# DLRM tower: id broadcast and the high/low table split rerouted through the PE, triangle packs padded, engine plans rewritten

A Trainium2 kernel in raw Bass, reviewed for correctness before it was run.

## The reference

~~~python
import numpy as np
import jax
import jax.numpy as jnp
def _softmax(x, axis=-1):
    return jax.nn.softmax(x, axis=axis)
def _gelu(x):
    return jax.nn.gelu(x, approximate=True)
def _silu(x):
    return jax.nn.silu(x)
def _sigmoid(x):
    return jax.nn.sigmoid(x)
def _layernorm(x, axis=-1, eps=1e-05):
    m = jnp.mean(x, axis=axis, keepdims=True)
    v = jnp.var(x, axis=axis, keepdims=True)
    return (x - m) / jnp.sqrt(v + eps)
def _scatter_add(tgt, idx, src, axis=0):
    return tgt.at[idx].add(src)
def _segment_sum(src, seg, n):
    return jax.ops.segment_sum(src, seg, n)
kernel_name = 'mk_dlrm_tower_d1_rec_r8_5defe3'
def setup_inputs(seed: int=0):
    np.random.seed(seed)
    _w = jnp.asarray
    def _rec_inputs():
        import jax
        import jax.numpy as jnp
        _tk = jax.random.key(seed)
        ids = jnp.stack([jax.random.randint(jax.random.fold_in(_tk, 200 + f), (512,), 0, v, jnp.int32) for f, v in enumerate([125000, 12500, 1000, 12500, 12500, 1000, 12500, 12500, 1250, 1000, 12500, 1000, 1250, 1000, 1250, 12500, 1250, 12500, 1000, 1250, 1000, 1250, 1000, 1000, 1250, 1250])], axis=1)
        tbl_0 = 0.05 * jax.random.normal(jax.random.fold_in(_tk, 500 + 0), (125000, 128), jnp.float32)
        tbl_1 = 0.05 * jax.random.normal(jax.random.fold_in(_tk, 500 + 1), (12500, 128), jnp.float32)
        tbl_2 = 0.05 * jax.random.normal(jax.random.fold_in(_tk, 500 + 2), (1000, 128), jnp.float32)
        tbl_3 = 0.05 * jax.random.normal(jax.random.fold_in(_tk, 500 + 3), (12500, 128), jnp.float32)
        tbl_4 = 0.05 * jax.random.normal(jax.random.fold_in(_tk, 500 + 4), (12500, 128), jnp.float32)
        tbl_5 = 0.05 * jax.random.normal(jax.random.fold_in(_tk, 500 + 5), (1000, 128), jnp.float32)
        tbl_6 = 0.05 * jax.random.normal(jax.random.fold_in(_tk, 500 + 6), (12500, 128), jnp.float32)
        tbl_7 = 0.05 * jax.random.normal(jax.random.fold_in(_tk, 500 + 7), (12500, 128), jnp.float32)
        tbl_8 = 0.05 * jax.random.normal(jax.random.fold_in(_tk, 500 + 8), (1250, 128), jnp.float32)
        tbl_9 = 0.05 * jax.random.normal(jax.random.fold_in(_tk, 500 + 9), (1000, 128), jnp.float32)
        tbl_10 = 0.05 * jax.random.normal(jax.random.fold_in(_tk, 500 + 10), (12500, 128), jnp.float32)
        tbl_11 = 0.05 * jax.random.normal(jax.random.fold_in(_tk, 500 + 11), (1000, 128), jnp.float32)
        tbl_12 = 0.05 * jax.random.normal(jax.random.fold_in(_tk, 500 + 12), (1250, 128), jnp.float32)
        tbl_13 = 0.05 * jax.random.normal(jax.random.fold_in(_tk, 500 + 13), (1000, 128), jnp.float32)
        tbl_14 = 0.05 * jax.random.normal(jax.random.fold_in(_tk, 500 + 14), (1250, 128), jnp.float32)
        tbl_15 = 0.05 * jax.random.normal(jax.random.fold_in(_tk, 500 + 15), (12500, 128), jnp.float32)
        tbl_16 = 0.05 * jax.random.normal(jax.random.fold_in(_tk, 500 + 16), (1250, 128), jnp.float32)
        tbl_17 = 0.05 * jax.random.normal(jax.random.fold_in(_tk, 500 + 17), (12500, 128), jnp.float32)
        tbl_18 = 0.05 * jax.random.normal(jax.random.fold_in(_tk, 500 + 18), (1000, 128), jnp.float32)
        tbl_19 = 0.05 * jax.random.normal(jax.random.fold_in(_tk, 500 + 19), (1250, 128), jnp.float32)
        tbl_20 = 0.05 * jax.random.normal(jax.random.fold_in(_tk, 500 + 20), (1000, 128), jnp.float32)
        tbl_21 = 0.05 * jax.random.normal(jax.random.fold_in(_tk, 500 + 21), (1250, 128), jnp.float32)
        tbl_22 = 0.05 * jax.random.normal(jax.random.fold_in(_tk, 500 + 22), (1000, 128), jnp.float32)
        tbl_23 = 0.05 * jax.random.normal(jax.random.fold_in(_tk, 500 + 23), (1000, 128), jnp.float32)
        tbl_24 = 0.05 * jax.random.normal(jax.random.fold_in(_tk, 500 + 24), (1250, 128), jnp.float32)
        tbl_25 = 0.05 * jax.random.normal(jax.random.fold_in(_tk, 500 + 25), (1250, 128), jnp.float32)
        _rk = jax.random.fold_in(_tk, 7)
        r_bottom_output = -0.000520686 + 1.00062 * jax.random.normal(jax.random.fold_in(_rk, 101), (512, 128), jnp.float32)
        W_top1 = 0.0456912 * jax.random.normal(jax.random.fold_in(_tk, 801), (479, 512), jnp.float32)
        W_top2 = 0.0441942 * jax.random.normal(jax.random.fold_in(_tk, 802), (512, 256), jnp.float32)
        W_top3 = 0.0625 * jax.random.normal(jax.random.fold_in(_tk, 803), (256, 1), jnp.float32)
        b_top1 = jnp.zeros((512,), jnp.float32)
        b_top2 = jnp.zeros((256,), jnp.float32)
        return (r_bottom_output, ids, tbl_0, tbl_1, tbl_2, tbl_3, tbl_4, tbl_5, tbl_6, tbl_7, tbl_8, tbl_9, tbl_10, tbl_11, tbl_12, tbl_13, tbl_14, tbl_15, tbl_16, tbl_17, tbl_18, tbl_19, tbl_20, tbl_21, tbl_22, tbl_23, tbl_24, tbl_25, W_top1, b_top1, W_top2, b_top2, W_top3)
    r_bottom_output, ids, tbl_0, tbl_1, tbl_2, tbl_3, tbl_4, tbl_5, tbl_6, tbl_7, tbl_8, tbl_9, tbl_10, tbl_11, tbl_12, tbl_13, tbl_14, tbl_15, tbl_16, tbl_17, tbl_18, tbl_19, tbl_20, tbl_21, tbl_22, tbl_23, tbl_24, tbl_25, W_top1, b_top1, W_top2, b_top2, W_top3 = _rec_inputs()
    def _L0_rec_setup():
        import jax, jax.numpy as jnp
        import numpy as np
        NUM_FEATURES = 27
        _TRIU_I, _TRIU_J = np.triu_indices(NUM_FEATURES, k=1)
        key = jax.random.key(seed)
        k1, k2 = jax.random.split(key)
        bottom_output = jax.random.normal(k1, (2048, 128), dtype=jnp.float32)
        embeddings = jax.random.normal(k2, (2048, 26, 128), dtype=jnp.float32)
        return {'bottom_output': bottom_output, 'embeddings': embeddings}
    _L0_rec_all = _L0_rec_setup()
    _L0_rec_in = {k: v for k, v in _L0_rec_all.items() if k in ()}
    del _L0_rec_all
    return {'r_bottom_output': r_bottom_output, 'ids': ids, 'tbl_0': tbl_0, 'tbl_1': tbl_1, 'tbl_2': tbl_2, 'tbl_3': tbl_3, 'tbl_4': tbl_4, 'tbl_5': tbl_5, 'tbl_6': tbl_6, 'tbl_7': tbl_7, 'tbl_8': tbl_8, 'tbl_9': tbl_9, 'tbl_10': tbl_10, 'tbl_11': tbl_11, 'tbl_12': tbl_12, 'tbl_13': tbl_13, 'tbl_14': tbl_14, 'tbl_15': tbl_15, 'tbl_16': tbl_16, 'tbl_17': tbl_17, 'tbl_18': tbl_18, 'tbl_19': tbl_19, 'tbl_20': tbl_20, 'tbl_21': tbl_21, 'tbl_22': tbl_22, 'tbl_23': tbl_23, 'tbl_24': tbl_24, 'tbl_25': tbl_25, 'W_top1': W_top1, 'b_top1': b_top1, 'W_top2': W_top2, 'b_top2': b_top2, 'W_top3': W_top3}
def reference(r_bottom_output, ids, tbl_0, tbl_1, tbl_2, tbl_3, tbl_4, tbl_5, tbl_6, tbl_7, tbl_8, tbl_9, tbl_10, tbl_11, tbl_12, tbl_13, tbl_14, tbl_15, tbl_16, tbl_17, tbl_18, tbl_19, tbl_20, tbl_21, tbl_22, tbl_23, tbl_24, tbl_25, W_top1, b_top1, W_top2, b_top2, W_top3):
    import jax
    import jax.numpy as jnp
    def _L0_rec_ref(bottom_output, embeddings):
        import jax, jax.numpy as jnp
        import numpy as np
        NUM_FEATURES = 27
        _TRIU_I, _TRIU_J = np.triu_indices(NUM_FEATURES, k=1)
        all_emb = jnp.concatenate([bottom_output[:, None, :], embeddings], axis=1)
        gram = jnp.einsum('bfd,bgd->bfg', all_emb, all_emb)
        return gram[:, _TRIU_I, _TRIU_J]
    e = jnp.stack([tbl_0[ids[:, 0]], tbl_1[ids[:, 1]], tbl_2[ids[:, 2]], tbl_3[ids[:, 3]], tbl_4[ids[:, 4]], tbl_5[ids[:, 5]], tbl_6[ids[:, 6]], tbl_7[ids[:, 7]], tbl_8[ids[:, 8]], tbl_9[ids[:, 9]], tbl_10[ids[:, 10]], tbl_11[ids[:, 11]], tbl_12[ids[:, 12]], tbl_13[ids[:, 13]], tbl_14[ids[:, 14]], tbl_15[ids[:, 15]], tbl_16[ids[:, 16]], tbl_17[ids[:, 17]], tbl_18[ids[:, 18]], tbl_19[ids[:, 19]], tbl_20[ids[:, 20]], tbl_21[ids[:, 21]], tbl_22[ids[:, 22]], tbl_23[ids[:, 23]], tbl_24[ids[:, 24]], tbl_25[ids[:, 25]]], axis=1)
    z = _L0_rec_ref(r_bottom_output, e)
    z = z.reshape(z.shape[0], -1)
    h = jnp.concatenate([z, r_bottom_output], axis=1)
    h = jnp.maximum(h @ W_top1 + b_top1, 0.0)
    h = jnp.maximum(h @ W_top2 + b_top2, 0.0)
    y = h @ W_top3
    return y
_drawn_inputs = setup_inputs
def setup_inputs(seed=0):
    import zlib
    import numpy as np
    out = dict(_drawn_inputs(seed))
    spreads = {'b_top1': (0.0, 0.1), 'b_top2': (0.0, 0.1)}
    factors = {}
    for name, (base, spread) in spreads.items():
        noise = np.random.default_rng([zlib.crc32(name.encode()), seed]).standard_normal(out[name].shape)
        drawn = base * np.exp(spread * noise) if base else spread * noise
        out[name] = jnp.asarray(drawn.astype(out[name].dtype))
    for name, factor in factors.items():
        out[name] = (out[name] * factor).astype(out[name].dtype)
    return out
~~~

## The kernel before

This version passed the check below.

~~~python
from contextlib import ExitStack
import concourse.bass as bass
from concourse import mybir
FP32 = mybir.dt.float32
FP32R = mybir.dt.float32r
INT32 = mybir.dt.int32
ALU = mybir.AluOpType
ACT = mybir.ActivationFunctionType
MORE = [24]
def feature_slots(small, first_half, F):
    looked_up = small + MORE
    return looked_up + [f for f in range(1, F) if f not in looked_up] + [0]
def triangle(F, CH):
    rows = [F - 1 - CH * m for m in range(F // CH)]
    return rows, [sum(rows[:m]) for m in range(len(rows))]
def dlrm_program(nc, bottom_t, ids, ids_t, tables, small, first_half, w1_pairs, w1_bottom, b1, W2, b2, W3, y_out):
    P = 128
    D, B = bottom_t.shape
    TABLES = len(tables)
    F = TABLES + 1
    TILES = B // P
    GS = 4
    GROUPS = P // GS
    FS = P // GS
    H1, H2 = W2.shape
    N1, N2 = H1 // P, H2 // P
    slots = feature_slots(small, first_half, F)
    slot_of = {f: s for s, f in enumerate(slots)}
    by_lookup = small + MORE
    LK = len(by_lookup)
    Q = 125
    NR = [tables[f - 1].shape[0] // Q for f in by_lookup]
    assert all(tables[f - 1].shape[0] == Q * n for f, n in zip(by_lookup, NR))
    MR = max(NR)
    KINDS = sorted(set(NR))
    EVEN = Q // 16 * 16
    WB, PB = 3, 3
    CHUNKS_A = [1, 1, 1, 1, 1, 1, 1, 1, 1]
    def chunks_a(q):
        return sum(CHUNKS_A[:q])
    def chunks_v(q):
        return sum(NR[:q]) - chunks_a(q)
    RA, RV = 3, 12
    RI = 3
    TU = 4
    bounds = list(range(LK, F - 1, TU)) + [F - 1]
    units = list(zip(bounds[:-1], bounds[1:]))
    U = len(units)
    FU = 10
    GB = 4
    GU = 2 * GB
    NG = GROUPS // GU
    last = TILES - 1
    CH = 3
    rows, first_row = triangle(F, CH)
    KZ = sum(rows)
    PACKS = len(rows)
    WEIGHTS = 6
    POOL_PACKS, ACT_PACKS = 3, 3
    def steps(text):
        return [(w[0], int(w[1:] or 0)) for w in text.split()]
    PE_PLAN = steps("""s0 t0 s1 s2 t1 s3 t2 s4 t3 t4 s5 t5 s6 t6 s7 t7 s8 t8 t9 g0 g1 t10 g2 g3 t11 g4 g5 g6 t12 g7 a0 t13
        a1 t14 a2 a3 g8 g9 t15 g10 g11 b0 t16 b1 c0 a4 a5 t17 a6 a7 b2 b3 t18 c1 t19 a8 a9 g12 g13 g14 g15
        a10 a11 b4 b5 c2 a12 a13 a14 a15 b6 b7 c3""")
    ACT_PLAN = steps("""o2 h0 o1 h1 h2 e0 y0 o1 h3 e1 h4 o1 e2 y1 h5 o1 e3 y2 h6 e4 y3 y4 h7 k0 e5 y5 h8 o3 e6 y6 e7 y7 e8
        y8 y9 z0 z1 y10 z2 z3 y11 z4 z5 z6 y12 z7 a0 y13 y14 a1 z8 z9 y15 z10 z11 b0 y16 c0 a2 y17 a3 b1 y18
        y19 a4 z12 z13 z14 z15 p a5 b2 c2 a6 a7 b3""")
    DVE_PLAN = steps("""o10 l0 o4 l1 o4 l2 o8 l3 o3 l4 o7 l5 o8 l6 o7 l7 o3 l8 o9 z0 z1 z2 z3 z4 z5 z6 z7 a0 a1 z8 z9 z10
        z11 b0 a2 a3 b1 c1 a4 z12 z13 z14 z15 a5 b2 a6 a7 b3 c3""")
    SP_PLAN = steps("""d0 w0 d1 w1 d2 w2 d3 w3 k d4 w4 d5 w5 d6 w6 d7 w7 d8 w8 m p0 p1 p2 p3""")
    EARLY = sum(kind == "t" for kind, _ in PE_PLAN[:PE_PLAN.index(("g", 0))])
    fills = [({"s": "e", "t": "y"}[kind], n) for kind, n in PE_PLAN if kind == "s" or kind == "t" and n >= EARLY]
    copies = {"act": [x for x in ACT_PLAN if x[0] in "eyk"], "dve": [x for x in DVE_PLAN if x[0] in "eyk"]}
    def copier(x):
        return "act" if x in copies["act"] else "dve"
    def copied(x):
        return copies[copier(x)].index(x) + 1
    def in_order(plan, kind):
        return [n for k, n in plan if k == kind]
    assert in_order(PE_PLAN, "s") == list(range(LK))
    assert in_order(PE_PLAN, "t") == list(range(U * TILES))
    assert in_order(PE_PLAN, "g") == list(range(NG * TILES))
    assert in_order(PE_PLAN, "a") == list(range(N1 * TILES))
    assert sum(in_order(ACT_PLAN, "o")) == chunks_a(LK) and sum(in_order(DVE_PLAN, "o")) == chunks_v(LK)
    ctx = ExitStack()
    with ctx:
        def sb(name, shape, dt=FP32):
            return ctx.enter_context(nc.sbuf_tensor(name, shape, dt))
        def pb(name, shape):
            return ctx.enter_context(nc.psum_tensor(name, shape, FP32))
        def sem(name):
            return ctx.enter_context(nc.semaphore(name))
        idx = sb("idx", [P, TILES, TABLES], INT32)
        ident = sb("ident", [P, P])
        row_int = sb("row_int", [P, len(KINDS), MR], INT32)
        row = sb("row", [P, len(KINDS), MR])
        minus_row = sb("minus_row", [P, len(KINDS), MR])
        feat = sb("feat", [P, FU, TU, D])
        whole = sb("whole", [Q, WB, MR, D])
        hi = sb("hi", [Q, PB, MR, D], FP32R)
        lo = sb("lo", [Q, PB, MR, D], FP32R)
        ids_all = sb("ids_all", [P, RI, B], INT32)
        distance = sb("distance", [Q, B])
        onehot_a = sb("onehot_a", [Q, RA, B], FP32R)
        onehot_v = sb("onehot_v", [Q, RV, B], FP32R)
        featT = sb("featT", [D, TILES, GROUPS, GS, FS])
        bottomT = sb("bottomT", [D, B])
        z = sb("z", [FS * TILES, F, P])
        zT = sb("zT", [P, TILES, CH, P])
        w1z = sb("w1z", [KZ, CH, H1])
        w1b = sb("w1b", [D, H1])
        w2 = sb("w2", [P, N1, H2])
        w3 = sb("w3", [P, N2])
        b1c = sb("b1c", [P, N1])
        b2c = sb("b2c", [P, N2])
        h1 = sb("h1", [P, N1, P])
        h2 = sb("h2", [P, N2, P])
        y = sb("y", [1, B])
        psX = [pb(f"psX{i}", [P, TU, P]) for i in range(2)]
        psG = [pb(f"psG{i}", [P, 2, 512]) for i in range(2)]
        psL = [pb(f"psL{i}", [P, 4, P]) for i in range(2)]
        idx_in = sem("idx_in")
        bottom_in = sem("bottom_in")
        rows_in = [sem(f"rows_in_{k}") for k in range(U * TILES)]
        whole_in = [sem(f"whole_in_{i}") for i in range(WB)]
        ids_in = [sem(f"ids_in_{i}") for i in range(RI)]
        weights_in = sem("weights_in")
        ident_zeroed = sem("ident_zeroed")
        ident_made = sem("ident_made")
        row_numbered = sem("row_numbered")
        row_made = sem("row_made")
        minus_row_made = sem("minus_row_made")
        pads_zeroed = sem("pads_zeroed")
        hi_made = sem("hi_made")
        lo_made = sem("lo_made")
        distance_made = sem("distance_made")
        onehot_a_made = sem("onehot_a_made")
        onehot_v_made = sem("onehot_v_made")
        onehot_a_used = sem("onehot_a_used")
        onehot_v_used = sem("onehot_v_used")
        units_transposed = sem("units_transposed")
        fcopied_a = sem("fcopied_a")
        fcopied_v = sem("fcopied_v")
        gram_done = sem("gram_done")
        zcopied_a = sem("zcopied_a")
        zcopied_v = sem("zcopied_v")
        packed = [sem(f"packed_{t}") for t in range(TILES)]
        packed_by_pool = sem("packed_by_pool")
        packed_by_act = sem("packed_by_act")
        l1_done = sem("l1_done")
        h1_a = sem("h1_a")
        h1_v = sem("h1_v")
        l2_done = sem("l2_done")
        h2_a = sem("h2_a")
        h2_v = sem("h2_v")
        l3_done = sem("l3_done")
        y_made = sem("y_made")
        y_out_done = sem("y_out_done")
        fcopied = {"act": fcopied_a, "dve": fcopied_v}
        block = ctx.enter_context(nc.Block())
        def samples(t):
            return featT[:, t].rearrange("d g s f -> d s g f")
        def slot(s):
            return featT[:, :, :, :, s].rearrange("d t g s -> d t s g")
        def gram_block(n, s):
            v = psG[n % 2][FS * s:FS * s + F - 1, :, 0:GB * GS * F]
            return v.rearrange("i k (g s j) -> i s j k g", g=GB, s=GS)[:, s]
        def z_block(n, s):
            b0 = GROUPS * s + GU * (n % NG)
            return z[FS * (n // NG):FS * (n // NG) + F - 1, :, b0:b0 + GU].rearrange("i j (k g) -> i j k g", k=2)
        def transposed(k):
            if k < EARLY:
                return psG[k % 4 // 2][:, k % 2, :].rearrange("d (f b) -> d f b", f=TU)
            return psX[fills.index(("y", k)) % 2]
        def pack(eng, t, m, done):
            eng.dma_start(zT[first_row[m]:first_row[m] + rows[m], t, :, :],
                          z[FS * t + CH * m:FS * t + F - 1, CH * m:CH * m + CH, :]).then_inc(done, 16)
        @block.sync
        def _(sp):
            def load_ids(q):
                if q >= RI:
                    if chunks_a(q - RI + 1):
                        sp.wait_ge(onehot_a_made, chunks_a(q - RI + 1))
                    sp.wait_ge(onehot_v_made, chunks_v(q - RI + 1))
                f = by_lookup[q]
                sp.dma_start(ids_all[:, q % RI], ids_t[f - 1:f].to_broadcast([P, B])).then_inc(ids_in[q % RI], 16)
            def load_table(q):
                if q >= WB:
                    sp.wait_ge(lo_made, q - WB + 1)
                table = tables[by_lookup[q] - 1].rearrange("(q r) d -> q r d", r=NR[q])
                sp.dma_start(whole[0:EVEN, q % WB, 0:NR[q]], table[0:EVEN]).then_inc(whole_in[q % WB], 16)
                sp.dma_start(whole[EVEN:Q, q % WB, 0:NR[q]], table[EVEN:Q]).then_inc(whole_in[q % WB], 16)
            WEIGHT_LOADS = [
                (w1z[:], w1_pairs.rearrange("(c p) n -> p c n", c=CH)),
                (w1b[:], w1_bottom),
                (w2[:], W2.rearrange("(k p) n -> p k n", p=P)),
                (w3[:], W3.rearrange("(k p) o -> p (k o)", p=P)),
                (b1c[:], b1.rearrange("(k p) -> p k", p=P)),
                (b2c[:], b2.rearrange("(k p) -> p k", p=P)),
            ]
            def load_weights():
                with nc.allow_non_contiguous_dma(reason="a bias or a weight column over partitions"):
                    for dst, src in WEIGHT_LOADS:
                        sp.dma_start(dst, src).then_inc(weights_in, 16)
            def pack_tile(t):
                sp.wait_ge(zcopied_a, 2 * NG * (t + 1))
                sp.wait_ge(zcopied_v, 2 * NG * (t + 1))
                for m in range(POOL_PACKS + ACT_PACKS if t == last else 0, PACKS):
                    pack(sp, t, m, packed[t])
            sp.dma_start(idx[:], ids.rearrange("(t p) f -> p t f", p=P)).then_inc(idx_in, 16)
            for kind, n in SP_PLAN:
                if kind == "d":
                    load_ids(n)
                elif kind == "w":
                    load_table(n)
                elif kind == "k":
                    sp.dma_start(bottomT[:], bottom_t).then_inc(bottom_in, 16)
                elif kind == "m":
                    load_weights()
                elif kind == "p":
                    pack_tile(n)
            sp.wait_ge(y_made, TILES)
            sp.dma_start(y_out.rearrange("b o -> o b"), y[0:1, :]).then_inc(y_out_done, 16)
            sp.wait_ge(y_out_done, 16)
        @block.gpsimd
        def _(pool):
            nc.gpsimd.memset(ident[:], 0.0).then_inc(ident_zeroed, 1)
            for i, n in enumerate(KINDS):
                nc.gpsimd.iota(row_int[:, i], pattern=[[1, MR]], base=0, channel_multiplier=n).then_inc(row_numbered, 1)
            pool.wait_ge(ident_zeroed, 1)
            nc.gpsimd.affine_select(out=ident[:], in_=ident[:], compare_op=ALU.not_equal, fill=1.0, base=0,
                                    pattern=[[-1, P]], channel_multiplier=1).then_inc(ident_made, 1)
            pool.wait_ge(idx_in, 16)
            for k in range(U * TILES):
                t, u = divmod(k, U)
                if k >= FU:
                    pool.wait_ge(units_transposed, k - FU + 1)
                a, b = units[u]
                for i, f in enumerate(slots[a:b]):
                    nc.gpsimd.indirect_dma_start(
                        feat[:, k % FU, i, :], None, tables[f - 1],
                        bass.IndirectOffsetOnAxis(idx[:, t, f - 1:f], 0)).then_inc(rows_in[k], 16)
            pool.wait_ge(zcopied_a, 2 * NG * TILES)
            pool.wait_ge(zcopied_v, 2 * NG * TILES)
            for m in range(POOL_PACKS):
                pack(pool, last, m, packed_by_pool)
        @block.tensor
        def _(pe):
            def bank_free(n):
                if n >= 2:
                    former = fills[n - 2]
                    pe.wait_ge(fcopied[copier(former)], copied(former))
            def look_up(q):
                n = fills.index(("e", q))
                bank_free(n)
                out = psX[n % 2][:].rearrange("d f b -> d (f b)")
                pe.wait_ge(hi_made, q + 1)
                pe.wait_ge(lo_made, q + 1)
                ca = CHUNKS_A[q]
                for r in range(NR[q]):
                    if r < ca:
                        c = chunks_a(q) + r
                        onehot, made, used = onehot_a[:, c % RA, :], onehot_a_made, onehot_a_used
                    else:
                        c = chunks_v(q) + r - ca
                        onehot, made, used = onehot_v[:, c % RV, :], onehot_v_made, onehot_v_used
                    pe.wait_ge(made, c + 1)
                    nc.tensor.matmul(out, hi[:, q % PB, r, :], onehot, start=(r == 0), stop=False)
                    nc.tensor.matmul(out, lo[:, q % PB, r, :], onehot, start=False, stop=(r == NR[q] - 1)
                                     ).then_inc(used, 1)
            def transpose(k):
                a, b = units[k % U]
                if k < EARLY:
                    if k >= 4:
                        pe.wait_ge(fcopied[copier(("y", k - 4))], copied(("y", k - 4)))
                else:
                    bank_free(fills.index(("y", k)))
                if k == 0:
                    pe.wait_ge(ident_made, 1)
                pe.wait_ge(rows_in[k], 16 * (b - a))
                for i in range(b - a):
                    done = nc.tensor.transpose(transposed(k)[:, i, :], feat[:, k % FU, i, :], ident[:])
                done.then_inc(units_transposed, 1)
            def tile_written(t):
                needed = [("y", U * t + u) for u in range(U)] + [("k", 0)] + [("e", q) for q in range(LK)]
                for engine in ("act", "dve"):
                    counts = [copied(x) for x in needed if copier(x) == engine]
                    if counts:
                        pe.wait_ge(fcopied[engine], max(counts))
            def gram(n):
                t, v = divmod(n, NG)
                if v == 0:
                    tile_written(t)
                if n == 0:
                    pe.wait_ge(pads_zeroed, 1)
                    for k in range(max(EARLY - 4, 0), EARLY):
                        pe.wait_ge(fcopied[copier(("y", k))], copied(("y", k)))
                if n >= 2:
                    pe.wait_ge(zcopied_a, 2 * (n - 1))
                    pe.wait_ge(zcopied_v, 2 * (n - 1))
                for g in range(GU):
                    four = featT[:, t, GU * v + g]
                    later = four.rearrange("d s f -> d (s f)")[:, 1:FS * (GS - 1) + F]
                    done = nc.tensor.matmul(psG[n % 2][0:FS * (GS - 1) + F - 1, g // GB, (g % GB) * GS * F:(g % GB + 1) * GS * F],
                                            later, four[:, :, 0:F], start=True, stop=True)
                done.then_inc(gram_done, 1)
            h1_read = (h1_a, h1_v)
            h2_made = (h2_a, h2_v)
            def layer_1(n):
                t, o = divmod(n, N1)
                if n == 0:
                    pe.wait_ge(weights_in, 16 * WEIGHTS)
                    pe.wait_ge(bottom_in, 16)
                bank = (o + t) % 2
                if o == 1 and t >= 1:
                    pe.wait_ge(y_made, t)
                if o >= 2:
                    pe.wait_ge(h1_read[bank], 2 * t + o // 2)
                out = psL[bank][:, o // 2, :]
                nc.tensor.matmul(out, w1b[:, P * o:P * (o + 1)], bottomT[:, P * t:P * (t + 1)],
                                 start=True, stop=False)
                if o == 0:
                    others = POOL_PACKS + ACT_PACKS if t == last else 0
                    pe.wait_ge(packed[t], 16 * (PACKS - others))
                    if t == last and POOL_PACKS:
                        pe.wait_ge(packed_by_pool, 16 * POOL_PACKS)
                    if t == last and ACT_PACKS:
                        pe.wait_ge(packed_by_act, 16 * ACT_PACKS)
                for c in range(CH):
                    done = nc.tensor.matmul(out, w1z[:, c, P * o:P * (o + 1)], zT[0:KZ, t, c, :],
                                            start=False, stop=(c == CH - 1))
                done.then_inc(l1_done, 1)
            def layer_2(n):
                t, o = divmod(n, N2)
                first, second = (h1_a, h1_v) if t % 2 == 0 else (h1_v, h1_a)
                if o == 0:
                    pe.wait_ge(first, 2 * (t + 1))
                for c in range(N1):
                    if (o, c) == (0, 1):
                        pe.wait_ge(second, 2 * t + 1)
                    elif (o, c) == (0, N1 - 1):
                        pe.wait_ge(second, 2 * (t + 1))
                    done = nc.tensor.matmul(psL[(o + t) % 2][:, 2, :], w2[:, c, P * o:P * (o + 1)],
                                            h1[:, c, :], start=(c == 0), stop=(c == N1 - 1))
                done.then_inc(l2_done, 1)
            def layer_3(t):
                for c in range(N2):
                    pe.wait_ge(h2_made[(c + t) % 2], t + 1)
                    done = nc.tensor.matmul(psL[t % 2][0:1, 3, :], w3[:, c:c + 1], h2[:, c, :],
                                            start=(c == 0), stop=(c == N2 - 1))
                done.then_inc(l3_done, 1)
            for kind, n in PE_PLAN:
                if kind == "s":
                    look_up(n)
                elif kind == "t":
                    transpose(n)
                elif kind == "g":
                    gram(n)
                elif kind == "a":
                    layer_1(n)
                elif kind == "b":
                    layer_2(n)
                elif kind == "c":
                    layer_3(n)
        def copy_table(eng, eng_copy, q):
            n = fills.index(("e", q))
            eng.wait_ge(onehot_v_used, chunks_v(q + 1))
            return eng_copy(slot(q), psX[n % 2][:].rearrange("d t (s g) -> d t s g", s=GS))
        def copy_unit(eng, eng_copy, k):
            a, b = units[k % U]
            eng.wait_ge(units_transposed, k + 1)
            return eng_copy(samples(k // U)[:, :, :, a:b], transposed(k)[:, 0:b - a, :].rearrange("d f (s g) -> d s g f", s=GS))
        def copy_bottom(eng, eng_copy):
            eng.wait_ge(bottom_in, 16)
            return eng_copy(slot(slot_of[0]), bottomT[:].rearrange("d (t s g) -> d t s g", t=TILES, s=GS))
        @block.scalar
        def _(act):
            def act_copy(out, in_):
                return nc.scalar.activation(out, in_, ACT.Copy)
            def split_high(q):
                act.wait_ge(whole_in[q % WB], 32 * (q // WB + 1))
                if q >= PB:
                    act.wait_ge(onehot_v_used, chunks_v(q - PB + 1))
                nc.scalar.activation(hi[:, q % PB, 0:NR[q]], whole[:, q % WB, 0:NR[q]], ACT.Copy).then_inc(hi_made, 1)
            def make_onehot(k):
                q = next(i for i in range(LK) if chunks_a(i + 1) > k)
                r = k - chunks_a(q)
                act.wait_ge(ids_in[q % RI], 16 * (q // RI + 1))
                if k:
                    act.wait_ge(onehot_a_made, k)
                nc.scalar.activation(distance[:], ids_all[0:Q, q % RI], ACT.Abs,
                                     bias=minus_row[0:Q, KINDS.index(NR[q]), r:r + 1]).then_inc(distance_made, 1)
                act.wait_ge(distance_made, k + 1)
                if k >= RA:
                    act.wait_ge(onehot_a_used, k - RA + 1)
                nc.scalar.activation(onehot_a[:, k % RA, :], distance[:], ACT.Relu, bias=1.0,
                                     scale=-1.0).then_inc(onehot_a_made, 1)
            def copy_gram(n):
                act.wait_ge(gram_done, n + 1)
                for s in (0, 1):
                    nc.scalar.activation(z_block(n, s), gram_block(n, s), ACT.Copy).then_inc(zcopied_a, 1)
            def layer_1(n):
                t, i = divmod(n, N1 // 2)
                o = t % 2 + 2 * i
                if n == 0:
                    act.wait_ge(weights_in, 16 * WEIGHTS)
                act.wait_ge(l1_done, N1 * t + o + 1)
                nc.scalar.activation(h1[:, o, :], psL[0][:, o // 2, :], ACT.Relu,
                                     bias=b1c[:, o:o + 1]).then_inc(h1_a, 1)
            def layer_2(t):
                o = t % 2
                act.wait_ge(l2_done, N2 * t + o + 1)
                nc.scalar.activation(h2[:, o, :], psL[0][:, 2, :], ACT.Relu, bias=b2c[:, o:o + 1]).then_inc(h2_a, 1)
            def layer_3(t):
                act.wait_ge(l3_done, t + 1)
                nc.scalar.activation(y[0:1, P * t:P * (t + 1)], psL[0][0:1, 3, :], ACT.Copy).then_inc(y_made, 1)
            def pack_last():
                act.wait_ge(zcopied_a, 2 * NG * TILES)
                act.wait_ge(zcopied_v, 2 * NG * TILES)
                for m in range(POOL_PACKS, POOL_PACKS + ACT_PACKS):
                    pack(act, last, m, packed_by_act)
            act.wait_ge(row_numbered, len(KINDS))
            nc.scalar.activation(minus_row[:], row_int[:], ACT.Copy, scale=-1.0).then_inc(minus_row_made, 1)
            act.wait_ge(minus_row_made, 1)
            onehots = 0
            for kind, n in ACT_PLAN:
                if kind == "h":
                    split_high(n)
                elif kind == "o":
                    for _ in range(n):
                        make_onehot(onehots)
                        onehots += 1
                elif kind == "p":
                    pack_last()
                elif kind == "e":
                    copy_table(act, act_copy, n).then_inc(fcopied_a, 1)
                elif kind == "y":
                    copy_unit(act, act_copy, n).then_inc(fcopied_a, 1)
                elif kind == "k":
                    copy_bottom(act, act_copy).then_inc(fcopied_a, 1)
                elif kind == "z":
                    copy_gram(n)
                elif kind == "a":
                    layer_1(n)
                elif kind == "b":
                    layer_2(n)
                elif kind == "c":
                    layer_3(n)
        @block.vector
        def _(dve):
            def split_low(q):
                dve.wait_ge(hi_made, q + 1)
                nc.vector.tensor_tensor(lo[:, q % PB, 0:NR[q]], whole[:, q % WB, 0:NR[q]], hi[:, q % PB, 0:NR[q]],
                                        ALU.subtract).then_inc(lo_made, 1)
            def make_onehot(k):
                q = next(i for i in range(LK) if chunks_v(i + 1) > k)
                r = CHUNKS_A[q] + k - chunks_v(q)
                dve.wait_ge(ids_in[q % RI], 16 * (q // RI + 1))
                if k >= RV:
                    dve.wait_ge(onehot_v_used, k - RV + 1)
                nc.vector.tensor_scalar(onehot_v[:, k % RV, :], ids_all[0:Q, q % RI], row[0:Q, KINDS.index(NR[q]), r:r + 1],
                                        None, ALU.is_equal).then_inc(onehot_v_made, 1)
            def copy_gram(n):
                dve.wait_ge(gram_done, n + 1)
                for s in (2, 3):
                    nc.vector.tensor_copy(z_block(n, s), gram_block(n, s)).then_inc(zcopied_v, 1)
            def layer_1(n):
                t, i = divmod(n, N1 // 2)
                o = 1 - t % 2 + 2 * i
                if n == 0:
                    dve.wait_ge(weights_in, 16 * WEIGHTS)
                dve.wait_ge(l1_done, N1 * t + o + 1)
                nc.vector.tensor_scalar(h1[:, o, :], psL[1][:, o // 2, :], b1c[:, o:o + 1], 0.0,
                                        ALU.add, ALU.max).then_inc(h1_v, 1)
            def layer_2(t):
                o = 1 - t % 2
                dve.wait_ge(l2_done, N2 * t + o + 1)
                nc.vector.tensor_scalar(h2[:, o, :], psL[1][:, 2, :], b2c[:, o:o + 1], 0.0,
                                        ALU.add, ALU.max).then_inc(h2_v, 1)
            def layer_3(t):
                dve.wait_ge(l3_done, t + 1)
                nc.vector.tensor_copy(y[0:1, P * t:P * (t + 1)], psL[1][0:1, 3, :]).then_inc(y_made, 1)
            dve.wait_ge(row_numbered, len(KINDS))
            nc.vector.tensor_copy(row[:], row_int[:]).then_inc(row_made, 1)
            dve.wait_ge(row_made, 1)
            nc.vector.memset(featT[:, :, :, :, F:FS], 0.0).then_inc(pads_zeroed, 1)
            onehots = 0
            for kind, n in DVE_PLAN:
                if kind == "l":
                    split_low(n)
                elif kind == "o":
                    for _ in range(n):
                        make_onehot(onehots)
                        onehots += 1
                elif kind == "e":
                    copy_table(dve, nc.vector.tensor_copy, n).then_inc(fcopied_v, 1)
                elif kind == "y":
                    copy_unit(dve, nc.vector.tensor_copy, n).then_inc(fcopied_v, 1)
                elif kind == "k":
                    copy_bottom(dve, nc.vector.tensor_copy).then_inc(fcopied_v, 1)
                elif kind == "z":
                    copy_gram(n)
                elif kind == "a":
                    layer_1(n)
                elif kind == "b":
                    layer_2(n)
                elif kind == "c":
                    layer_3(n)
def kernel(**inputs):
    import numpy as _np
    import concourse.bacc as _bacc
    from concourse import mybir as _mybir
    from concourse.bass_utils import run_bass_kernel_spmd as _run
    nc = _bacc.Bacc("TRN2", target_bir_lowering=False, num_devices=1)
    F = 1 + inputs["ids"].shape[1]
    table_names = [f"tbl_{i}" for i in range(F - 1)]
    small = [f for f in range(1, F) if inputs[table_names[f - 1]].shape[0] == 1000][:8]
    first_half = 7
    W1 = _np.asarray(inputs["W_top1"])
    slots, CH = feature_slots(small, first_half, F), 3
    rows, first_row = triangle(F, CH)
    w1_pairs = _np.zeros((CH, sum(rows), W1.shape[1]), W1.dtype)
    for i in range(F):
        for j in range(i + 1, F):
            f, g = sorted((slots[i], slots[j]))
            pair = f * (F - 1) - f * (f - 1) // 2 + g - f - 1
            w1_pairs[i % CH, first_row[i // CH] + j - (CH * (i // CH) + 1)] = W1[pair]
    laid_out = {
        "bottom_t": _np.asarray(inputs["r_bottom_output"]).T,
        "ids": inputs["ids"],
        "ids_t": _np.asarray(inputs["ids"]).T,
        "w1_pairs": w1_pairs.reshape(-1, W1.shape[1]),
        "w1_bottom": W1[F * (F - 1) // 2:],
        "b1": inputs["b_top1"], "W2": inputs["W_top2"], "b2": inputs["b_top2"], "W3": inputs["W_top3"],
        **{name: inputs[name] for name in table_names},
    }
    arrays, args = {}, {}
    for name, value in laid_out.items():
        a = _np.ascontiguousarray(value)
        arrays[f"in_{name}"] = a
        args[name] = nc.dram_tensor(f"in_{name}", a.shape, _mybir.dt.from_np(a.dtype), kind="ExternalInput").ap()
    y = nc.dram_tensor("out_y", (inputs["ids"].shape[0], 1), _mybir.dt.float32, kind="ExternalOutput").ap()
    dlrm_program(nc, args["bottom_t"], args["ids"], args["ids_t"], [args[n] for n in table_names], small, first_half,
                 args["w1_pairs"], args["w1_bottom"], args["b1"], args["W2"], args["b2"], args["W3"], y)
    r = _run(nc, [arrays], core_ids=[0])
    return r.results[0]["out_y"]
~~~

## The change

The looked-up ids are loaded once as 26 rows. The PE spreads each row over 128 partitions with a broadcast identity column, and ScalarE subtracts each partition's first table row, which replaces nine broadcast DMAs. The rounded high half of each table is copied into PSUM by an identity matmul, so VectorE's subtraction has only one SBUF input. Two packs of the pair triangle gain a zero-weighted row so that their DMAs divide over more engines, and the per-engine plans are rewritten around the new steps.

~~~diff
--- before.py
+++ after.py
@@ -11,8 +11,9 @@
     looked_up = small + MORE
     return looked_up + [f for f in range(1, F) if f not in looked_up] + [0]
 def triangle(F, CH):
     rows = [F - 1 - CH * m for m in range(F // CH)]
+    rows = [n + 1 if n in (23, 17) else n for n in rows]
     return rows, [sum(rows[:m]) for m in range(len(rows))]
 def dlrm_program(nc, bottom_t, ids, ids_t, tables, small, first_half, w1_pairs, w1_bottom, b1, W2, b2, W3, y_out):
     P = 128
     D, B = bottom_t.shape
@@ -58,17 +59,17 @@
     WEIGHTS = 6
     POOL_PACKS, ACT_PACKS = 3, 3
     def steps(text):
         return [(w[0], int(w[1:] or 0)) for w in text.split()]
-    PE_PLAN = steps("""s0 t0 s1 s2 t1 s3 t2 s4 t3 t4 s5 t5 s6 t6 s7 t7 s8 t8 t9 g0 g1 t10 g2 g3 t11 g4 g5 g6 t12 g7 a0 t13
-        a1 t14 a2 a3 g8 g9 t15 g10 g11 b0 t16 b1 c0 a4 a5 t17 a6 a7 b2 b3 t18 c1 t19 a8 a9 g12 g13 g14 g15
-        a10 a11 b4 b5 c2 a12 a13 a14 a15 b6 b7 c3""")
-    ACT_PLAN = steps("""o2 h0 o1 h1 h2 e0 y0 o1 h3 e1 h4 o1 e2 y1 h5 o1 e3 y2 h6 e4 y3 y4 h7 k0 e5 y5 h8 o3 e6 y6 e7 y7 e8
-        y8 y9 z0 z1 y10 z2 z3 y11 z4 z5 z6 y12 z7 a0 y13 y14 a1 z8 z9 y15 z10 z11 b0 y16 c0 a2 y17 a3 b1 y18
-        y19 a4 z12 z13 z14 z15 p a5 b2 c2 a6 a7 b3""")
-    DVE_PLAN = steps("""o10 l0 o4 l1 o4 l2 o8 l3 o3 l4 o7 l5 o8 l6 o7 l7 o3 l8 o9 z0 z1 z2 z3 z4 z5 z6 z7 a0 a1 z8 z9 z10
-        z11 b0 a2 a3 b1 c1 a4 z12 z13 z14 z15 a5 b2 a6 a7 b3 c3""")
-    SP_PLAN = steps("""d0 w0 d1 w1 d2 w2 d3 w3 k d4 w4 d5 w5 d6 w6 d7 w7 d8 w8 m p0 p1 p2 p3""")
+    PE_PLAN = steps("""i0 i1 i2 i3 i4 x0 i5 x1 s0 i6 x2 t0 s1 i7 x3 t1 s2 i8 x4 t2 s3 x5 t3 s4 x6 t4 s5 x7 t5 s6 x8 t6 s7
+        s8 t7 t8 t9 g0 g1 g2 t10 g3 g4 t11 g5 g6 g7 t12 a0 a1 t13 t14 a2 a3 g8 g9 t15 g10 g11 b0 t16 b1 c0
+        a4 a5 t17 a6 a7 b2 b3 t18 t19 c1 a8 g12 g13 g14 g15 a9 a10 a11 b4 b5 c2 a12 a13 a14 a15 b6 b7 c3""")
+    ACT_PLAN = steps("""i0 i1 o1 i2 h0 i3 h1 o1 h2 o1 i4 k0 e0 y0 h3 i5 o1 e1 y1 h4 i6 o1 e2 h5 y2 o1 i7 e3 h6 y3 i8 o1 e4
+        y4 h7 o1 e5 h8 y5 o1 e6 y6 e7 e8 y7 y8 y9 z0 z1 z2 y10 z3 z4 y11 z5 z6 z7 y12 a0 y13 y14 a1 z8 z9
+        y15 z10 z11 b0 y16 c0 a2 y17 a3 b1 y18 y19 a4 z12 z13 z14 z15 p a5 b2 c2 a6 a7 b3""")
+    DVE_PLAN = steps("""o12 l0 l1 o7 l2 o7 l3 o7 l4 o7 l5 o7 l6 o7 l7 o7 l8 o2 z0 z1 z2 z3 z4 z5 z6 z7 a0 a1 z8 z9 z10 z11
+        b0 a2 a3 b1 c1 z12 z13 z14 z15 a4 a5 b2 a6 a7 b3 c3""")
+    SP_PLAN = steps("""w0 w1 w2 w3 k w4 w5 w6 w7 w8 m p0 p1 p2 p3""")
     EARLY = sum(kind == "t" for kind, _ in PE_PLAN[:PE_PLAN.index(("g", 0))])
     fills = [({"s": "e", "t": "y"}[kind], n) for kind, n in PE_PLAN if kind == "s" or kind == "t" and n >= EARLY]
     copies = {"act": [x for x in ACT_PLAN if x[0] in "eyk"], "dve": [x for x in DVE_PLAN if x[0] in "eyk"]}
     def copier(x):
@@ -91,16 +92,20 @@
         def sem(name):
             return ctx.enter_context(nc.semaphore(name))
         idx = sb("idx", [P, TILES, TABLES], INT32)
         ident = sb("ident", [P, P])
-        row_int = sb("row_int", [P, len(KINDS), MR], INT32)
-        row = sb("row", [P, len(KINDS), MR])
-        minus_row = sb("minus_row", [P, len(KINDS), MR])
+        ident_r = sb("ident_r", [P, P], FP32R)
+        first_int = sb("first_int", [P, len(KINDS)], INT32)
+        minus_first = sb("minus_first", [P, len(KINDS)])
+        count_int = sb("count_int", [P, MR], INT32)
+        minus_count = sb("minus_count", [P, MR])
         feat = sb("feat", [P, FU, TU, D])
         whole = sb("whole", [Q, WB, MR, D])
         hi = sb("hi", [Q, PB, MR, D], FP32R)
         lo = sb("lo", [Q, PB, MR, D], FP32R)
-        ids_all = sb("ids_all", [P, RI, B], INT32)
+        ids_rows = sb("ids_rows", [TABLES, B], INT32)
+        ids_r = sb("ids_r", [TABLES, B], FP32R)
+        ids_rel = sb("ids_rel", [P, RI, B])
         distance = sb("distance", [Q, B])
         onehot_a = sb("onehot_a", [Q, RA, B], FP32R)
         onehot_v = sb("onehot_v", [Q, RV, B], FP32R)
         featT = sb("featT", [D, TILES, GROUPS, GS, FS])
@@ -122,17 +127,22 @@
         idx_in = sem("idx_in")
         bottom_in = sem("bottom_in")
         rows_in = [sem(f"rows_in_{k}") for k in range(U * TILES)]
         whole_in = [sem(f"whole_in_{i}") for i in range(WB)]
-        ids_in = [sem(f"ids_in_{i}") for i in range(RI)]
+        ids_in = sem("ids_in")
+        ids_rounded = sem("ids_rounded")
+        ids_spread = sem("ids_spread")
+        ids_rel_made = sem("ids_rel_made")
         weights_in = sem("weights_in")
         ident_zeroed = sem("ident_zeroed")
         ident_made = sem("ident_made")
-        row_numbered = sem("row_numbered")
-        row_made = sem("row_made")
-        minus_row_made = sem("minus_row_made")
+        ident_r_made = sem("ident_r_made")
+        numbered = sem("numbered")
+        minus_first_made = sem("minus_first_made")
+        minus_count_made = sem("minus_count_made")
         pads_zeroed = sem("pads_zeroed")
         hi_made = sem("hi_made")
+        hi_copied = sem("hi_copied")
         lo_made = sem("lo_made")
         distance_made = sem("distance_made")
         onehot_a_made = sem("onehot_a_made")
         onehot_v_made = sem("onehot_v_made")
@@ -162,29 +172,22 @@
             return featT[:, t].rearrange("d g s f -> d s g f")
         def slot(s):
             return featT[:, :, :, :, s].rearrange("d t g s -> d t s g")
         def gram_block(n, s):
-            v = psG[n % 2][FS * s:FS * s + F - 1, :, 0:GB * GS * F]
+            v = psG[n % 2][FS * s:FS * s + F, :, 0:GB * GS * F]
             return v.rearrange("i k (g s j) -> i s j k g", g=GB, s=GS)[:, s]
         def z_block(n, s):
             b0 = GROUPS * s + GU * (n % NG)
-            return z[FS * (n // NG):FS * (n // NG) + F - 1, :, b0:b0 + GU].rearrange("i j (k g) -> i j k g", k=2)
+            return z[FS * (n // NG):FS * (n // NG) + F, :, b0:b0 + GU].rearrange("i j (k g) -> i j k g", k=2)
         def transposed(k):
             if k < EARLY:
-                return psG[k % 4 // 2][:, k % 2, :].rearrange("d (f b) -> d f b", f=TU)
+                return psG[0][:, k % 2, :].rearrange("d (f b) -> d f b", f=TU)
             return psX[fills.index(("y", k)) % 2]
         def pack(eng, t, m, done):
             eng.dma_start(zT[first_row[m]:first_row[m] + rows[m], t, :, :],
-                          z[FS * t + CH * m:FS * t + F - 1, CH * m:CH * m + CH, :]).then_inc(done, 16)
+                          z[FS * t + CH * m:FS * t + CH * m + rows[m], CH * m:CH * m + CH, :]).then_inc(done, 16)
         @block.sync
         def _(sp):
-            def load_ids(q):
-                if q >= RI:
-                    if chunks_a(q - RI + 1):
-                        sp.wait_ge(onehot_a_made, chunks_a(q - RI + 1))
-                    sp.wait_ge(onehot_v_made, chunks_v(q - RI + 1))
-                f = by_lookup[q]
-                sp.dma_start(ids_all[:, q % RI], ids_t[f - 1:f].to_broadcast([P, B])).then_inc(ids_in[q % RI], 16)
             def load_table(q):
                 if q >= WB:
                     sp.wait_ge(lo_made, q - WB + 1)
                 table = tables[by_lookup[q] - 1].rearrange("(q r) d -> q r d", r=NR[q])
@@ -207,12 +210,11 @@
                 sp.wait_ge(zcopied_v, 2 * NG * (t + 1))
                 for m in range(POOL_PACKS + ACT_PACKS if t == last else 0, PACKS):
                     pack(sp, t, m, packed[t])
             sp.dma_start(idx[:], ids.rearrange("(t p) f -> p t f", p=P)).then_inc(idx_in, 16)
+            sp.dma_start(ids_rows[:], ids_t).then_inc(ids_in, 16)
             for kind, n in SP_PLAN:
-                if kind == "d":
-                    load_ids(n)
-                elif kind == "w":
+                if kind == "w":
                     load_table(n)
                 elif kind == "k":
                     sp.dma_start(bottomT[:], bottom_t).then_inc(bottom_in, 16)
                 elif kind == "m":
@@ -225,9 +227,10 @@
         @block.gpsimd
         def _(pool):
             nc.gpsimd.memset(ident[:], 0.0).then_inc(ident_zeroed, 1)
             for i, n in enumerate(KINDS):
-                nc.gpsimd.iota(row_int[:, i], pattern=[[1, MR]], base=0, channel_multiplier=n).then_inc(row_numbered, 1)
+                nc.gpsimd.iota(first_int[:, i:i + 1], pattern=[[0, 1]], base=0, channel_multiplier=n).then_inc(numbered, 1)
+            nc.gpsimd.iota(count_int[:], pattern=[[1, MR]], base=0, channel_multiplier=0).then_inc(numbered, 1)
             pool.wait_ge(ident_zeroed, 1)
             nc.gpsimd.affine_select(out=ident[:], in_=ident[:], compare_op=ALU.not_equal, fill=1.0, base=0,
                                     pattern=[[-1, P]], channel_multiplier=1).then_inc(ident_made, 1)
             pool.wait_ge(idx_in, 16)
@@ -249,8 +252,29 @@
             def bank_free(n):
                 if n >= 2:
                     former = fills[n - 2]
                     pe.wait_ge(fcopied[copier(former)], copied(former))
+            def spread_ids(q):
+                f = by_lookup[q]
+                if q == 0:
+                    pe.wait_ge(ids_rounded, 1)
+                    pe.wait_ge(ident_r_made, 1)
+                if q >= 2:
+                    pe.wait_ge(ids_rel_made, q - 1)
+                nc.tensor.matmul(psL[q % 2][:].rearrange("p o b -> p (o b)"),
+                                 ident_r[0:TABLES, f - 1:f].to_broadcast([TABLES, P]), ids_r[:],
+                                 start=True, stop=True).then_inc(ids_spread, 1)
+            def copy_high(q):
+                pe.wait_ge(hi_made, q + 1)
+                if q:
+                    pe.wait_ge(lo_made, q)
+                if q == 0:
+                    pe.wait_ge(ident_r_made, 1)
+                for i in range(2):
+                    done = nc.tensor.matmul(psG[1][0:Q, i, 0:NR[q] // 2 * D], ident_r[0:Q, 0:Q],
+                                            hi[:, q % PB, NR[q] // 2 * i:NR[q] // 2 * (i + 1), :].rearrange("q r d -> q (r d)"),
+                                            start=True, stop=True)
+                done.then_inc(hi_copied, 1)
             def look_up(q):
                 n = fills.index(("e", q))
                 bank_free(n)
                 out = psX[n % 2][:].rearrange("d f b -> d (f b)")
@@ -270,10 +294,10 @@
                                      ).then_inc(used, 1)
             def transpose(k):
                 a, b = units[k % U]
                 if k < EARLY:
-                    if k >= 4:
-                        pe.wait_ge(fcopied[copier(("y", k - 4))], copied(("y", k - 4)))
+                    if k >= 2:
+                        pe.wait_ge(fcopied[copier(("y", k - 2))], copied(("y", k - 2)))
                 else:
                     bank_free(fills.index(("y", k)))
                 if k == 0:
                     pe.wait_ge(ident_made, 1)
@@ -292,17 +316,17 @@
                 if v == 0:
                     tile_written(t)
                 if n == 0:
                     pe.wait_ge(pads_zeroed, 1)
-                    for k in range(max(EARLY - 4, 0), EARLY):
+                    for k in range(max(EARLY - 2, 0), EARLY):
                         pe.wait_ge(fcopied[copier(("y", k))], copied(("y", k)))
                 if n >= 2:
                     pe.wait_ge(zcopied_a, 2 * (n - 1))
                     pe.wait_ge(zcopied_v, 2 * (n - 1))
                 for g in range(GU):
                     four = featT[:, t, GU * v + g]
-                    later = four.rearrange("d s f -> d (s f)")[:, 1:FS * (GS - 1) + F]
-                    done = nc.tensor.matmul(psG[n % 2][0:FS * (GS - 1) + F - 1, g // GB, (g % GB) * GS * F:(g % GB + 1) * GS * F],
+                    later = four.rearrange("d s f -> d (s f)")[:, 1:FS * (GS - 1) + F + 1]
+                    done = nc.tensor.matmul(psG[n % 2][0:FS * (GS - 1) + F, g // GB, (g % GB) * GS * F:(g % GB + 1) * GS * F],
                                             later, four[:, :, 0:F], start=True, stop=True)
                 done.then_inc(gram_done, 1)
             h1_read = (h1_a, h1_v)
             h2_made = (h2_a, h2_v)
@@ -351,8 +375,12 @@
                 done.then_inc(l3_done, 1)
             for kind, n in PE_PLAN:
                 if kind == "s":
                     look_up(n)
+                elif kind == "i":
+                    spread_ids(n)
+                elif kind == "x":
+                    copy_high(n)
                 elif kind == "t":
                     transpose(n)
                 elif kind == "g":
                     gram(n)
@@ -384,18 +412,29 @@
                 nc.scalar.activation(hi[:, q % PB, 0:NR[q]], whole[:, q % WB, 0:NR[q]], ACT.Copy).then_inc(hi_made, 1)
             def make_onehot(k):
                 q = next(i for i in range(LK) if chunks_a(i + 1) > k)
                 r = k - chunks_a(q)
-                act.wait_ge(ids_in[q % RI], 16 * (q // RI + 1))
-                if k:
+                act.wait_ge(ids_rel_made, q + 1)
+                if k == 0:
+                    act.wait_ge(minus_count_made, 1)
+                else:
                     act.wait_ge(onehot_a_made, k)
-                nc.scalar.activation(distance[:], ids_all[0:Q, q % RI], ACT.Abs,
-                                     bias=minus_row[0:Q, KINDS.index(NR[q]), r:r + 1]).then_inc(distance_made, 1)
+                nc.scalar.activation(distance[:], ids_rel[0:Q, q % RI], ACT.Abs,
+                                     bias=minus_count[0:Q, r:r + 1]).then_inc(distance_made, 1)
                 act.wait_ge(distance_made, k + 1)
                 if k >= RA:
                     act.wait_ge(onehot_a_used, k - RA + 1)
                 nc.scalar.activation(onehot_a[:, k % RA, :], distance[:], ACT.Relu, bias=1.0,
                                      scale=-1.0).then_inc(onehot_a_made, 1)
+            def relate_ids(q):
+                act.wait_ge(ids_spread, q + 1)
+                if q >= RI:
+                    if chunks_a(q - RI + 1):
+                        act.wait_ge(onehot_a_made, chunks_a(q - RI + 1))
+                    act.wait_ge(onehot_v_made, chunks_v(q - RI + 1))
+                kind = KINDS.index(NR[q])
+                nc.scalar.activation(ids_rel[:, q % RI], psL[q % 2][:].rearrange("p o b -> p (o b)"), ACT.Identity,
+                                     bias=minus_first[:, kind:kind + 1]).then_inc(ids_rel_made, 1)
             def copy_gram(n):
                 act.wait_ge(gram_done, n + 1)
                 for s in (0, 1):
                     nc.scalar.activation(z_block(n, s), gram_block(n, s), ACT.Copy).then_inc(zcopied_a, 1)
@@ -418,15 +457,18 @@
                 act.wait_ge(zcopied_a, 2 * NG * TILES)
                 act.wait_ge(zcopied_v, 2 * NG * TILES)
                 for m in range(POOL_PACKS, POOL_PACKS + ACT_PACKS):
                     pack(act, last, m, packed_by_act)
-            act.wait_ge(row_numbered, len(KINDS))
-            nc.scalar.activation(minus_row[:], row_int[:], ACT.Copy, scale=-1.0).then_inc(minus_row_made, 1)
-            act.wait_ge(minus_row_made, 1)
+            act.wait_ge(numbered, len(KINDS) + 1)
+            nc.scalar.activation(minus_first[:], first_int[:], ACT.Copy, scale=-1.0).then_inc(minus_first_made, 1)
+            nc.scalar.activation(minus_count[:], count_int[:], ACT.Copy, scale=-1.0).then_inc(minus_count_made, 1)
+            act.wait_ge(minus_first_made, 1)
             onehots = 0
             for kind, n in ACT_PLAN:
                 if kind == "h":
                     split_high(n)
+                elif kind == "i":
+                    relate_ids(n)
                 elif kind == "o":
                     for _ in range(n):
                         make_onehot(onehots)
                         onehots += 1
@@ -448,19 +490,22 @@
                     layer_3(n)
         @block.vector
         def _(dve):
             def split_low(q):
-                dve.wait_ge(hi_made, q + 1)
-                nc.vector.tensor_tensor(lo[:, q % PB, 0:NR[q]], whole[:, q % WB, 0:NR[q]], hi[:, q % PB, 0:NR[q]],
-                                        ALU.subtract).then_inc(lo_made, 1)
+                dve.wait_ge(hi_copied, q + 1)
+                half = NR[q] // 2
+                nc.vector.tensor_tensor(
+                    lo[:, q % PB, 0:NR[q]].rearrange("q (i r) d -> q i (r d)", i=2),
+                    whole[:, q % WB, 0:NR[q]].rearrange("q (i r) d -> q i (r d)", i=2),
+                    psG[1][0:Q, :, 0:half * D], ALU.subtract).then_inc(lo_made, 1)
             def make_onehot(k):
                 q = next(i for i in range(LK) if chunks_v(i + 1) > k)
                 r = CHUNKS_A[q] + k - chunks_v(q)
-                dve.wait_ge(ids_in[q % RI], 16 * (q // RI + 1))
+                dve.wait_ge(ids_rel_made, q + 1)
                 if k >= RV:
                     dve.wait_ge(onehot_v_used, k - RV + 1)
-                nc.vector.tensor_scalar(onehot_v[:, k % RV, :], ids_all[0:Q, q % RI], row[0:Q, KINDS.index(NR[q]), r:r + 1],
-                                        None, ALU.is_equal).then_inc(onehot_v_made, 1)
+                nc.vector.tensor_scalar(onehot_v[:, k % RV, :], ids_rel[0:Q, q % RI], float(r), None,
+                                        ALU.is_equal).then_inc(onehot_v_made, 1)
             def copy_gram(n):
                 dve.wait_ge(gram_done, n + 1)
                 for s in (2, 3):
                     nc.vector.tensor_copy(z_block(n, s), gram_block(n, s)).then_inc(zcopied_v, 1)
@@ -479,11 +524,12 @@
                                         ALU.add, ALU.max).then_inc(h2_v, 1)
             def layer_3(t):
                 dve.wait_ge(l3_done, t + 1)
                 nc.vector.tensor_copy(y[0:1, P * t:P * (t + 1)], psL[1][0:1, 3, :]).then_inc(y_made, 1)
-            dve.wait_ge(row_numbered, len(KINDS))
-            nc.vector.tensor_copy(row[:], row_int[:]).then_inc(row_made, 1)
-            dve.wait_ge(row_made, 1)
+            dve.wait_ge(ident_made, 1)
+            nc.vector.tensor_copy(ident_r[:], ident[:]).then_inc(ident_r_made, 1)
+            dve.wait_ge(ids_in, 16)
+            nc.vector.tensor_copy(ids_r[:], ids_rows[:]).then_inc(ids_rounded, 1)
             nc.vector.memset(featT[:, :, :, :, F:FS], 0.0).then_inc(pads_zeroed, 1)
             onehots = 0
             for kind, n in DVE_PLAN:
                 if kind == "l":
~~~

## The check

The check is the build for the chip, then a run in the instruction-level simulator with its race detector on. The run must end, and the outputs must be finite and agree with the reference within bounds. The ways it can end:

A. it passes
B. a data race: two accesses to the same memory (SBUF, PSUM or DRAM) that nothing orders, a PSUM bank conflict among them
C. a semaphore race: a wait that different increments can meet, or an increment or clear that is not ordered with a wait and can change what the wait sees
D. deadlock or hang: instructions wait on each other for ever, whether the build finds the cycle, the simulator stops, or the run times out
E. NaN or inf turns up in an output or on the way
F. wrong values: finite, but they differ from the reference by more than the check allows
G. a read of memory that was never written or still holds another tile's data, or an access out of bounds
H. the build refuses the kernel: no space, an operand or instruction that the hardware rules do not allow, or a check of the builder such as low-precision accumulation
I. the chip stops the program with an error

## The review, before the run

Constants: LK=9, NR=8 for all nine, KINDS=[8], `chunks_a(q)=q`, `chunks_v(q)=7q`, U=5, EARLY=10. All `e`, `y` and `k` copies are on ACT.

**Deadlock (largest change).**
- Plan counts: ACT has nine `o1`. DVE has 12+7·7+2=63.
- ACT `i4` needs `onehot_v_made` ≥ 14. DVE chunk 13 needs `onehot_v_used` ≥ 2, hence `s0`. PE reaches `s0` after `i5` (ids_rel ≥ 4, from ACT `i3`) and `x1` (`h1`, `l0`). All of these precede ACT `i4`.
- ACT `i5` needs 21 chunks. Chunks 19 and 20 need used ≥ 8 and 9, hence `s1`. `s1` follows PE `i6` (ids_rel ≥ 5, ACT `i4`), `x2` and `t0`.
- The pattern repeats through `i8`, which needs 42 chunks and therefore `s4`. The last `o2` needs used ≥ 51, which `s7` supplies.
- SP `w3` waits for `l0` before `k`. ACT `k0` comes after `i4`, which is no earlier than `l0`. No cycle.
- The tail closes: `a2` needs ACT `a0`, `t14` needs `y12`, ACT `a4` needs `a8` (before `g12`), and DVE `a4` needs `a9` after `g15`.

**psL.** One bank per id parity. `pe.wait_ge(ids_rel_made, q - 1)` protects the read from two steps before. `layer_1` has no explicit wait on the last two spreads. However, `s8` waited for `onehot_a_made` ≥ 9, which ACT reaches only after waiting for `ids_rel_made` ≥ 9. Ordered.

**psG.**
- `copy_high` owns psG[1]. It waits `lo_made` ≥ q, and DVE waits `hi_copied` ≥ q+1.
- Early transposes now stay in psG[0], one bank each, with the matching k−2 wait.
- `g0` waits for y8 and y9. `g1` follows `s8`, which waited `lo_made` ≥ 9.
- VectorE reads one PSUM operand, within the limit on the Trainium skill's PSUM page.

**hi, lo, whole, ids_rel.**
- `split_high` waits for the s(q−3) uses, and x(q−3) is earlier on the PE.
- `split_low` no longer waits on `hi_made` directly. `hi_copied` implies it, and x(q) follows s(q−3), so `lo` is free.
- The table reload waits on `lo_made`, which implies that ACT also read `whole`.
- ids_rel's three slots are guarded by both one-hot counts.

**Single-use semaphores.** `numbered` gets two increments and is waited at 2. `ids_in`, `ids_rounded` and `ident_r_made` each match their wait.

**Padded packs.**
- Rows become 26,24,20,18,14,11,8,5,2, summing to 128. The last zT row is 127.
- Packs 1 and 3 read z partitions through 32t+26, which `z_block` now writes (27 rows).
- The extra gram row is feature 27, zeroed in `featT[:, :, :, :, F:FS]`. `later` ends at 124, giving M=96+27=123. Weights there stay zero in `w1_pairs`.
- Host and device share `triangle`.

**Layer banks and groups.** Each accumulation group is contiguous on the PE. h1 and h2 are rewritten only after `l1_done` or `l2_done` counts that follow their last reads.

**Space.** SBUF sums to about 206,900 bytes per partition, under the roughly 208 KiB given on the SBUF page of the Trainium skill. PSUM stays at 8 banks.

**Numerics.**
- Looked-up ids are below 1000 and need ten significant bits. FP32R should hold that, though its exact width is not shown.
- Larger ids may round, but they meet zero weights and remain finite.
- `id - 8p == r` is the old test rearranged.
- The identity copy of `hi` returns the same rounded values, so `lo` is unchanged.

**Least trusted.** The legality of the new PE operands: `ident_r[0:TABLES, f - 1:f].to_broadcast([TABLES, P])` as a step-0 stationary operand, and the 125-column FP32R identity. The Trainium skill's PSUM page mentions float32r matmuls without giving a rule that excludes either. Both operands are written as FP32R. The one-element `iota` with `pattern=[[0, 1]]` is also new.

Chances: A 0.80, B 0.03, C 0.02, D 0.03, E 0.01, F 0.03, G 0.02, H 0.05, I 0.01.
Forecast: A.

## The result

The version passed the check. It also gave the right result on a Trainium2 chip.

## Why

No earlier try and no run with a part left out is shown. The pass and the right result on the chip are the evidence. The reasons below come from reading the code, and every slip named here is not run.

**The plans do not block each other.** All nine looked-up tables have NR=8, so `chunks_a(q)` is q and `chunks_v(q)` is 7q.
- On the PE, `s0` stands before `i6`. `i6` waits for `ids_rel_made` ≥ 5, which ACT `i4` supplies.
- ACT `i4` waits for `onehot_v_made` ≥ 14. With RV=12, the DVE's chunks 12 and 13 need `onehot_v_used` ≥ 1 and ≥ 2. `s0` gives seven.
- If `i6` stood before `s0`, the PE would wait in `i6` for ACT `i4`. ACT would wait for the DVE, and the DVE would wait for `s0`, which the PE had not reached.

**The tail edits belong together.** The PE now runs `a8 g12 g13 g14 g15 a9`.
- DVE `a4` waits for `l1_done` ≥ 10, which `a9` supplies. `g14` waits for `zcopied_v` ≥ 26, which DVE `z12` completes.
- The DVE plan places `z12`–`z15` before `a4`, so both are met.
- With the old DVE order, `a4` stood before `z12`. The DVE would have waited in `a4` for `a9`, while the PE stood earlier, in `g14`, waiting for `z12`.

**psG has two tenants before the gram.** Early transposes use `psG[0][:, k % 2, :]`, and their wait is now on copy k−2, which matches two banks.
- `copy_high` uses psG[1] and waits with `pe.wait_ge(lo_made, q)`, so the DVE has read the previous table's copy.
- `g1` comes after `s8`, which waited for `lo_made` ≥ 9.
- `g0` waits for the copies of transposes 8 and 9.
- Keeping the old k−4 distance would have let a transpose overwrite a bank that ACT had not yet copied.

**psL passes from the id spread to the layers.** `spread_ids` waits for `ids_rel_made` ≥ q−1. `layer_1` has no wait of its own on the last two spreads. `s8` needs `onehot_a_made` ≥ 9, and ACT makes that chunk only after `act.wait_ge(ids_rel_made, q + 1)` with q=8.

**hi and lo slots.** `split_low` lost its wait on `hi_made`. `hi_copied` replaces it, because `copy_high` itself waits on `hi_made`. On the PE, each x(q) with q ≥ 3 stands after s(q−3), so the `lo` slot is free by then.

**The padded packs read only written bytes.** Packs 1 and 3 grow to 24 and 18 rows and reach z partition 32t+26.
- `z_block` now covers F=27 rows.
- The added gram row multiplies slot 27, which `nc.vector.memset(featT[:, :, :, :, F:FS], 0.0)` zeroes.
- `later` ends at 124, so slot 27 of the fourth sample is included and the output has 123 partitions.
- Host and device both call `triangle`, so the new `w1_pairs` rows stay zero and line up.
- Growing `triangle` without widening `z_block` would have made those packs read z rows that nothing writes.

**Numbers.** The broadcast column of `ident_r` is one in a single row, so a spread matmul returns one table's ids on every partition. VectorE's test on id − 8p is exact equality, so an id below 1000 must come through FP32R unchanged. The identity matmul must also return `hi` unchanged for `lo` to hold the remainder.

**Not settled.** The width of FP32R is not shown. The pass shows that ids and `hi` came through well enough for the bounds, not that every such copy is bit-exact. No timings are shown.

## On a chip

A simulator pass alone leaves open whether the PE on silicon carries FP32R ids and the `hi` copy through an identity matmul as the model does. Here the reported chip run gave the right result, which answers this as far as that run goes. This rests on the code and that report; no rule for the width of FP32R is shown.

## The review in hindsight

The forecast was right. The deciding step was the trace with numbers of the three-engine loop: "ACT `i4` needs `onehot_v_made` ≥ 14. DVE chunk 13 needs `onehot_v_used` ≥ 2, hence `s0`." Followed through `i8` and the tail, it closed the deadlock risk, which the review headed as the largest change, in a version that rewrites four engine plans.

The review also found a handover with no wait of its own, psL from the last spreads to `layer_1`. It closed that by way of `s8` and `onehot_a_made` ≥ 9 and did not take it on trust.

One step is weaker than the rest. "The identity copy of `hi` returns the same rounded values" is stated flatly, although it rests on the same unshown FP32R behaviour that the review marks as uncertain for the ids. The place it trusted least, the legality of the step-0 FP32R stationary operand and the 125-column identity, turned out to be accepted by the build.

## What to carry to other kernels

When engine orders are rewritten by hand, write each wait as a count, find the step on the other engine that supplies it, and check that this step does not stand behind the waiter's own later work. When a direct wait is dropped or a buffer gets a new tenant, name the chain of waits that still orders the last read before the next write. When a DMA is padded to more rows, follow the added rows back to the instruction that writes them, and check that the weights they meet are zero.
